# A change to a kernel

A Trainium2 kernel in raw Bass for eight cores. Each change is traced through the code before it is run; then its result is given, and at the end why.

## The inputs

From the reference program:

~~~python
kernel_name = 'mk_xattn_seq_d2_seqx_r4_d8e294'
~~~

The reference program's inputs, by name, type and shape, before any split over the cores:

~~~text
x: float32 [8, 256, 512]
ctx_2048: float32 [8, 256, 512]
L0_xattn_Wq: float32 [32, 256]
L0_xattn_bq: float32 [32]
L0_xattn_Wk: float32 [32, 256]
L0_xattn_bk: float32 [32]
L0_xattn_Wv: float32 [256, 256]
L0_xattn_bv: float32 [256]
L1_xattn_ln1_w: float32 [512]
L1_xattn_ln1_b: float32 [512]
L1_xattn_ln2_w: float32 [512]
L1_xattn_ln2_b: float32 [512]
L1_xattn_maa_x: float32 [512]
L1_xattn_maa_w1: float32 [512, 160]
L1_xattn_maa_w2: float32 [5, 32, 512]
L1_xattn_maa_stack: float32 [1, 5, 512]
L1_xattn_time_decay: float32 [512]
L1_xattn_td_w1: float32 [512, 64]
L1_xattn_td_w2: float32 [64, 512]
L1_xattn_u: float32 [32, 16, 1]
L1_xattn_Wr: float32 [512, 512]
L1_xattn_Wk: float32 [512, 512]
L1_xattn_Wv: float32 [512, 512]
L1_xattn_Wg: float32 [512, 512]
L1_xattn_Wo: float32 [512, 512]
L1_xattn_gn_w: float32 [512]
L1_xattn_gn_b: float32 [512]
L1_xattn_ffn_maa_k: float32 [512]
L1_xattn_ffn_maa_r: float32 [512]
L1_xattn_Wfk: float32 [512, 512]
L1_xattn_Wfr: float32 [512, 512]
L1_xattn_Wfv: float32 [512, 512]
~~~

## The kernel

This version passes the check below. Parts that the changes do not touch are left out, as marked.

~~~python
from contextlib import ExitStack
import concourse.bass as bass
from concourse import mybir
ALU = mybir.AluOpType
ACT = mybir.ActivationFunctionType
AX_X = mybir.AxisListType.X
F32 = mybir.dt.float32
NCORES = 8
P = 128
TOK, E = 256, 512
NH = 2
T = TOK // NH
NT = E // P
DQ = 32
H, D = 32, 16
SL = E // P
G = D // SL
DM, DD = 32, 64
NMIX = 5
# ... lines 20 to 30 stand in the diff
VECS = ["ln1_w", "ln1_b", "maa_x", "time_decay", "u", "gn_w", "gn_b", "ln2_w", "ln2_b", "ffn_k", "ffn_r"]
IDENT0 = 0
BV0 = IDENT0 + P
VEC0 = BV0 + NH
MAA0 = VEC0 + len(VECS) * SL
CONST_W = MAA0 + NMIX * SL
# ... lines 37 to 45 stand in the diff
_INS = ["wqk", "bqk", "ctx", "x", "wv", "consts", "heads", "state", "maa_w1", "maa_w2", "td_w1", "td_w2",
        "Wv", "Wk", "Wr", "Wg", "Wo", "Wfk", "Wfr", "Wfv"]
def xattn_rwkv_kernel(nc, io, out_dram):
    with ExitStack() as ctx:
        def sb(name, *shape):
# ... lines 51 to 57 stand in the diff
        consts = sb("consts", P, CONST_W)
        heads = sb("heads", P, HEADS_W)
        state_in = sb("state_in", P, STATE_W)
        maa_w1 = sb("maa_w1", P, SL, NMIX * DM)
        maa_w2a = sb("maa_w2a", P, SL, P)
# ... lines 63 to 69 left out
        vecs = {n: consts[:, VEC0 + i * SL:VEC0 + (i + 1) * SL] for i, n in enumerate(VECS)}
# ... lines 71 to 76 left out
        wait_col = sb("wait_col", P, 1)
        x_in, ctx_in = sb("x_in", P, NH, E), sb("ctx_in", P, NH, E)
        th_ffn = sb("th_ffn", P, NH, E)
# ... lines 80 to 84 left out
        inv_diag = sb("inv_diag", P, NT, P)
        x_res = sb("x_res", P, NH, E)
        xn = sb("xn", P, NH, E)
        ln_stat, ln_mv, ln_var, ln_rstd = sb("ln_stat", P, NH, 6), sb("ln_mv", P, NH, 2), sb("ln_var", P, NH), sb("ln_rstd", P, NH)
        xa, sx = sb("xa", P, SL, ROW), sb("sx", P, SL, TOK)
        h_a = sb("h_a", P, TOK)
        low_act = sb("low_act", DD + DM, TOK)
# ... lines 92 to 100 stand in the diff
        bonus = exp_T[:, 0:2, :].rearrange("p a (c t) -> p (a c) t", t=TOK)
        bonus_v = exp_T[:, 2:4, :].rearrange("p a (c t) -> p (a c) t", t=TOK)
# ... lines 103 to 110 stand in the diff
        xn2 = xn
        xc, sx2 = xa, sx
        xk2, xr2 = ctx_in[:, :, :].rearrange("p a (c t) -> p (a c) t", t=TOK), x_in[:, :, :].rearrange("p a (c t) -> p (a c) t", t=TOK)
# ... lines 114 to 125 stand in the diff
        def slots(ps):
            return ps[:, :].rearrange("p (s t) -> p s t", t=T)
        def toks(h):
            return slice(h * T, (h + 1) * T)
        w_qk, ctx_landed, w_bqk, w_v0, w_const, w_heads, w_state, w_mix = (sem(n) for n in [
            "w_qk", "ctx_landed", "w_bqk", "w_v0", "w_const", "w_heads", "w_state", "w_mix"])
        x_landed = [sem(f"x{c}_landed") for c in range(NH)]
        w_landed = {n: sem(f"{n}_landed") for n in ["Wv", "Wk", "Wr", "Wg", "Wo", "Wfk", "Wfr", "Wfv"]}
        spread_ready = sem("spread_ready")
        vrep_landed = [sem(f"vrep{gp}_landed") for gp in range(G // GP)]
        out_stored = sem("out_stored")
        consts_set = sem("consts_set")
        q_filled, k_filled, q_ready, k_ready_a, v0_filled, vT_ready = sem("q_filled"), sem("k_filled"), sem("q_ready"), sem("k_ready_a"), sem("v0_filled"), sem("vT_ready")
        scores_filled, max_ready, exp_ready, sum_inv_ready = sem("scores_filled"), sem("max_ready"), sem("exp_ready"), sem("sum_inv_ready")
        attn_ready, attnT_filled = sem("attn_ready"), sem("attnT_filled")
        attnT_ready = [sem(f"attnT{n}_ready") for n in range(NT)]
        attn_filled, x_mid_ready = sem("attn_filled"), sem("x_mid_ready")
# ... lines 143 to 157 stand in the diff
        mean_filled, centred, sq_ready, var_filled, gstd_ready, grstd_ready = (sem(n) for n in [
            "mean_filled", "centred", "sq_ready", "var_filled", "gstd_ready", "grstd_ready"])
        weighted, normed, gated, wo_filled, x1_ready = (sem(n) for n in ["weighted", "normed", "gated", "wo_filled", "x1_ready"])
        gate_b_ready, wfk_x_ready = sem("gate_b_ready"), sem("wfk_x_ready")
        sx2_scaled = sem("sx2_scaled")
        shift_diff_ready, shift_filled, sx2_first_ready = sem("shift_diff_ready"), sem("shift_filled"), sem("sx2_first_ready")
        neg_mean2_ready, mean2_scaled = sem("neg_mean2_ready"), sem("mean2_scaled")
        stat2_ready, mv2_ready, lvar2_ready, lrstd2_ready, xn2_ready = (sem(n) for n in [
            "stat2_ready", "mv2_ready", "lvar2_ready", "lrstd2_ready", "xn2_ready"])
        fk1_filled = sem("fk1_filled")
# ... lines 168 to 181 stand in the diff
            return bank[FRONT_BANKS[h, use]]
        def filled(h, use):
            return AT[h, use] + 1
# ... lines 185 to 190 stand in the diff
        @block.sync
        def _(sp):
            def load(dst, src, s):
                sp.dma_start(dst, src).then_inc(s, 16)
# ... lines 195 to 224 left out
        W_MIX = 16 * 5
        CONSTS_SET = 4
        @block.tensor
        def _(pe):
            mm = nc.tensor.matmul
# ... lines 230 to 237 left out
            def attention_scores():
# ... lines 239 to 250 left out
                for n in range(NT):
                    rows = slice(n * DQ, (n + 1) * DQ)
# ... lines 253 to 276 left out
            def claim(h, use):
                ps = FRONT_BANKS[h, use]
                before = [u for u in FRONT[:AT[h, use]] if FRONT_BANKS[u] == ps]
                if before:
                    pe.wait_ge(*drained(*before[-1]))
                return bank[ps]
            def front_xnT(h):
# ... lines 284 to 287 left out
                last.then_inc(front_filled, 1)
            def front_w1_first():
                pe.wait_ge(w_mix, W_MIX)
# ... lines 291 to 294 left out
                last.then_inc(front_filled, 1)
            def front_w1_gate():
                ps = claim(0, "w1b")
                for s in range(SL):
                    last = mm(ps[DD:DD + DM, 0:T], maa_w1[:, s, P:NMIX * DM], xx[:, s, :], start=(s == 0), stop=(s == SL - 1))
# ... lines 300 to 315 stand in the diff
                if h > 0 or f == MIX_G:
                    pe.wait_ge(hb_ready, h + 1)
                ps = slots(claim(h, f"m{f}"))
                lo = f * DM % P
                w2, hid = (maa_w2a, h_a) if f * DM < P else (maa_w2b, h_b)
                for s in range(SL):
                    last = mm(ps[:, s, :], w2[lo:lo + DM, s, :], hid[lo:lo + DM, toks(h)], start=True, stop=True)
                last.then_inc(front_filled, 1)
            def project(h, use, name, f, outs=range(SL), last_part=True):
# ... lines 325 to 330 left out
                if last_part:
                    last.then_inc(front_filled, 1)
# ... lines 333 to 338 left out
            def td_hidden(h):
# ... lines 340 to 345 left out
                last.then_inc(front_filled, 1)
            def td_out(h):
                pe.wait_ge(tw_ready, h + 1)
# ... lines 349 to 351 left out
                last.then_inc(front_filled, 1)
            def wkv_bonus(h):
                pe.wait_ge(w_heads, 16)
                pe.wait_ge(bonus_ready, h + 1)
                for s in range(SL):
                    last = mm(head_bank[:, 0:T], head_sum, bonus[:, s, toks(h)], start=(s == 0), stop=(s == SL - 1))
# ... lines 358 to 369 stand in the diff
                pe.wait_ge(bonus_v_ready, h + 1)
                mm(reduce_bank[:, :], ident, bonus_v[:, :, toks(h)], start=False, stop=False)
            def head_means(h, src, ready, ps, done):
                for s in range(SL):
                    pe.wait_ge(ready, h * SL + s // PAIR * PAIR + PAIR)
                    last = mm(ps, head_mean, src[:, s, toks(h)], start=(s == 0), stop=(s == SL - 1))
                last.then_inc(done, 1)
            def token_sum(ps, x, w, slots_of, first, last, cols=slice(0, E)):
                for s in slots_of:
                    done = mm(ps[:, cols], x[:, s], w[:, s, cols], start=(first and s == slots_of[0]), stop=(last and s == slots_of[-1]))
# ... lines 380 to 387 stand in the diff
                pe.wait_ge(w_landed["Wo"], 16)
                pe.wait_ge(gate_b_ready, (h + 1) * SL)
                token_sum(wo_bank, gate_b[:, :, toks(h)], w_tok["Wo"], slots_of, False, False, cols)
            def back_wo(h):
# ... lines 392 to 395 left out
            def back_xcT(h):
                pe.wait_ge(xn2_ready, h + 1)
                for s in range(SL):
                    last = nc.tensor.transpose(slots(xcT_bank)[:, s, :], xn2[:, h, s * P:(s + 1) * P], ident)
# ... lines 400 to 406 stand in the diff
            def back_fk(outs):
                pe.wait_ge(w_landed["Wfk"], 16)
                ps = slots(claim(0, "fk"))
                pe.wait_ge(xc_ready, 1 + SL)
                for o in outs:
                    for w, x in ((w_proj["Wfk"], xc[:, :, 1:HROW]), (wfk_x, sx2[:, :, toks(0)])):
                        if o == 0 and w is wfk_x:
                            pe.wait_ge(sx2_ready, SL)
# ... lines 415 to 418 left out
                if outs[-1] == SL - 1:
                    last.then_inc(front_filled, 1)
            def back_fk_by_slot():
                for s in range(SL):
                    pe.wait_ge(xk2_ready, s + 1)
                    for o in range(SL):
                        if s == 0 and o == 0:
                            pe.wait_ge(relu_ready, 1)
                        last = mm(fk_bank[o][:, 0:T], w_proj["Wfk"][:, s, o, :], xk2[:, s, toks(1)], start=(s == 0), stop=(s == SL - 1))
                        if s == SL - 1:
# ... lines 429 to 434 stand in the diff
                pe.wait_ge(w_landed["Wfv"], 16)
                pe.wait_ge(kk_ready, (h + 1) * SL)
# ... lines 437 to 442 stand in the diff
                if slots_of[-1] == SL - 1:
                    last.then_inc(fv_filled, 1)
            pe.wait_ge(consts_set, 1)
# ... lines 446 to 528 left out
        def _(dve):
# ... lines 530 to 558 left out
            def normalise(dst, h, mean, inv_std, done):
                v.tensor_scalar(dst[:, h, :].rearrange("p (s g h) -> p h g s", s=SL, g=G), x_res[:, h, :].rearrange("p (h g s) -> p h g s", s=SL, g=G),
                                mean, inv_std, ALU.subtract, ALU.mult).then_inc(done, 1)
            def front_ln(h):
# ... lines 563 to 567 left out
                v.tensor_scalar(ln_var[:, h:h + 1], ln_mv[:, h, 1:2], EPS, None, ALU.add).then_inc(lvar_ready, 1)
# ... lines 569 to 571 left out
            def front_tokens(h):
                dve.wait_ge(w_const, 16)
                dve.wait_ge(xa_prev_ready, 1)
                for s in range(SL):
                    now = xa[:, s, h * T + 1:(h + 1) * T + 1]
                    dve.wait_ge(xa_ready, s + 1)
# ... lines 578 to 587 stand in the diff
                else:
                    dve.wait_ge(front_filled, filled(h, f"m{f}"))
                    ps = slots(front_bank(h, f"m{f}"))
                    for s in range(SL):
                        last = v.scalar_tensor_tensor(xm[f][:, s, :], ps[:, s, :], maa_stack[:, f, s:s + 1], sx[:, s, toks(h)], ALU.add, ALU.mult)
                    last.then_inc(mixed[f], 1)
                if h > 0 and f == MIX_W:
                    return
                dve.wait_ge(mixed[f], h + 1)
                v.tensor_tensor(xm[f][:, :, :], xm[f][:, :, :], xa[:, :, h * T + 1:(h + 1) * T + 1], ALU.add).then_inc(xm_ready[f], 1)
            def wkv_bonus(h):
                dve.wait_ge(k_ready, KEYS_READY[h])
                dve.wait_ge(ru_ready, (h + 1) * SL)
                v.tensor_tensor(bonus[:, :, toks(h)], bonus[:, :, toks(h)], k_sb[:, :, toks(h)], ALU.mult).then_inc(bonus_ready, 1)
            def wkv_bonus_v(h):
# ... lines 603 to 646 stand in the diff
                m_row = mean_of.unsqueeze(1).to_broadcast([P, PAIR, T])
                for q in range(0, SL, PAIR):
                    v.tensor_tensor(y[:, q:q + PAIR, toks(h)], y[:, q:q + PAIR, toks(h)], m_row, ALU.subtract).then_inc(centred, PAIR)
            def back_weight(h):
                dve.wait_ge(gate_w_ready, (h + 1) * SL)
                dve.wait_ge(centred, (h + 1) * SL)
                v.tensor_tensor(yw[:, :, toks(h)], y[:, :, toks(h)], gate_w[:, :, toks(h)], ALU.mult).then_inc(weighted, 1)
            def back_scale(h):
# ... lines 655 to 659 left out
                for s in range(0, SL, step):
                    r_row = rstd[:, toks(h)].unsqueeze(1).to_broadcast([P, step, T])
                    v.tensor_tensor(yw[:, s:s + step, toks(h)], yw[:, s:s + step, toks(h)], r_row, ALU.mult).then_inc(normed, step)
# ... lines 663 to 673 left out
            def back_keys(h):
                for s in range(SL):
                    now, n = xc[:, s, h * T + 1:(h + 1) * T + 1], h * SL + s + 1
# ... lines 677 to 680 left out
            def back_receptance(h):
                now = xc[:, :, h * T + 1:(h + 1) * T + 1]
                if h == 0:
                    dve.wait_ge(sx2_scaled, SL)
                    v.tensor_tensor(xr2[:, :, toks(h)], xr2[:, :, toks(h)], now, ALU.add).then_inc(xr2_ready, SL)
                    return
                dve.wait_ge(sx2_ready, (h + 1) * SL)
                for s in range(SL):
                    v.scalar_tensor_tensor(xr2[:, s, toks(h)], sx2[:, s, toks(h)], vecs["ffn_r"][:, s:s + 1], now[:, s, :], ALU.mult, ALU.add).then_inc(xr2_ready, 1)
            def back_out(h):
                dve.wait_ge(th_ffn_ready, h + 1)
                for c, cols in enumerate(FV_COLS):
                    n = h * len(FV_COLS) + c + 1
                    dve.wait_ge(fv_filled, n)
                    v.scalar_tensor_tensor(th_ffn[:, h, cols], th_ffn[:, h, cols], 1.0, fv_bank[c][:, 0:cols.stop - cols.start], ALU.add, ALU.mult).then_inc(gated_ffn, 1)
                    dve.wait_ge(gated_ffn, n)
                    v.scalar_tensor_tensor(x_res[:, h, cols], th_ffn[:, h, cols], 0.5, x_res[:, h, cols], ALU.mult, ALU.add).then_inc(out_ready, 1)
# ... lines 698 to 704 stand in the diff
            front_ln(0)
            front_ln_apply(0)
            attention_residual(1)
# ... lines 708 to 712 left out
            front_ln_apply(1)
            mix(0, MIX_R)
            wkv_kv(0, 0)
# ... lines 716 to 768 stand in the diff
            back_scale(1)
            back_ln(1)
            back_ln_apply(1)
# ... lines 772 to 776 left out
        def _(act):
            a = nc.scalar.activation
            def attention_inputs():
                act.wait_ge(consts_set, CONSTS_SET)
                a(wait_col[:, :], half_neg[:, :], ACT.Exp)
                act.wait_ge(w_bqk, 16)
                act.wait_ge(k_filled, 1)
                a(k_rep, k_bank[:, :], ACT.Identity, bias=bqk[:, 1:2]).then_inc(k_ready_a, 1)
# ... lines 785 to 787 left out
            def value_copy(c):
                act.wait_ge(v0_filled, 2 * c + 2)
                a(vT[:, 2 * c:2 * c + 2, :].rearrange("p m c -> p (m c)"), value_bank[c][:, :], ACT.Copy).then_inc(vT_ready, 1)
            def attn_copy(n):
                act.wait_ge(attnT_filled, n + 1)
                a(exp_T[:, n, :], attnT_bank[n][:, :], ACT.Copy).then_inc(attnT_ready[n], 1)
            def front_prev():
                act.wait_ge(w_state, 16)
                a(xa[:, :, 0], prev_att, ACT.Copy).then_inc(xa_prev_ready, 1)
            def front_xa(h):
                act.wait_ge(front_filled, filled(h, "xnT"))
                ps = slots(front_bank(h, "xnT"))
                for s in range(SL):
                    a(xa[:, s, h * T + 1:(h + 1) * T + 1], ps[:, s, :], ACT.Identity, bias=vecs["ln1_b"][:, s:s + 1], scale=vecs["ln1_w"][:, s:s + 1]).then_inc(xa_ready, 1)
            def front_h(h):
                act.wait_ge(front_filled, filled(h, "w1"))
# ... lines 804 to 810 stand in the diff
            def td_hidden(h):
                act.wait_ge(front_filled, filled(h, "td1"))
# ... lines 813 to 827 stand in the diff
            def spread(g):
                act.wait_ge(front_filled, filled(0, f"spread{g}"))
                a(vrep[:, g, :, toks(0)], slots(front_bank(0, f"spread{g}")), ACT.Copy).then_inc(spread_ready, 1)
            def first_keys(use, some):
                act.wait_ge(front_filled, filled(0, use))
                a(k_sb[:, some, toks(0)], slots(front_bank(0, use))[:, some, :], ACT.Copy).then_inc(k_ready, 1)
            def front_gate(h):
                act.wait_ge(front_filled, filled(h, "g"))
                a(gate[:, :, toks(h)], slots(front_bank(h, "g")), ACT.Silu).then_inc(gate_ready, 1)
            def gate_affine(h):
                act.wait_ge(gate_ready, h + 1)
                act.wait_ge(front_filled, filled(1, "w1"))
                for s in range(SL):
                    a(gate_w[:, s, toks(h)], gate[:, s, toks(h)], ACT.Copy, scale=vecs["gn_w"][:, s:s + 1]).then_inc(gate_w_ready, 1)
# ... lines 842 to 844 left out
            def wkv_finish(h):
                act.wait_ge(reduced, (h + 1) * SL)
                for q in range(0, SL, PAIR):
                    a(y[:, q:q + PAIR, toks(h)], slots(reduce_bank)[:, q:q + PAIR, :], ACT.Copy).then_inc(y_ready, PAIR)
            def back_x1(h):
                act.wait_ge(stat2_ready, h + 1)
                a(x_res[:, h, :], wo_bank[:, :], ACT.Copy).then_inc(x1_ready, 1)
# ... lines 852 to 857 left out
            def back_gstd(h):
                act.wait_ge(var_filled, h + 1)
                a(rstd[:, toks(h)], var_of, ACT.Sqrt, bias=eps_col[:, 0:1]).then_inc(gstd_ready, 1)
            def mix_bias(h, f):
                act.wait_ge(front_filled, filled(h, f"m{f}"))
# ... lines 863 to 874 stand in the diff
                for s in range(SL):
                    a(wfk_x[:, s], w_proj["Wfk"][:, s], ACT.Copy, scale=vecs["ffn_k"][:, s:s + 1]).then_inc(wfk_x_ready, 1)
            def back_apply(h):
                act.wait_ge(mv2_ready, h + 1)
                a(ln2_neg_mean[:, :], ln2_mv[:, h, 0:1], ACT.Copy, scale=-1.0).then_inc(neg_mean2_ready, 1)
                act.wait_ge(neg_mean2_ready, 1)
                act.wait_ge(lrstd2_ready, h + 1)
                a(ln2_shift[:, :], ln2_neg_mean[:, :], ACT.Copy, scale=ln2_rstd[:, h:h + 1]).then_inc(mean2_scaled, 1)
                act.wait_ge(mean2_scaled, 1)
                a(xn2[:, h, :].rearrange("p (s g h) -> p h g s", s=SL, g=G), wo_bank[:, :].rearrange("p (h g s) -> p h g s", s=SL, g=G),
                  ACT.Identity, bias=ln2_shift[:, 0:1], scale=ln2_rstd[:, h:h + 1]).then_inc(xn2_ready, 1)
            def back_shift(h):
                act.wait_ge(shift_filled, h + 1)
                for s in range(SL):
                    a(sx2[:, s, h * T + 1:(h + 1) * T], slots(shift_bank)[:, s, 1:T], ACT.Copy, scale=vecs["ln2_w"][:, s:s + 1]).then_inc(sx2_ready, 1)
            def back_scale_shift(h):
                act.wait_ge(sx2_ready, (h + 1) * SL)
                act.wait_ge(sx2_first_ready, 1)
# ... lines 893 to 898 stand in the diff
            def back_xc(h):
                act.wait_ge(xcT_filled, h + 1)
                if h == 0:
                    a(xc[:, :, 0], prev_ffn, ACT.Copy).then_inc(xc_ready, 1)
# ... lines 903 to 905 left out
            def back_kk(h):
                if h == 0:
                    act.wait_ge(front_filled, filled(h, "fk"))
                    a(kk[h], slots(front_bank(h, "fk")), ACT.Relu).then_inc(relu_ready, 1)
                    act.wait_ge(relu_ready, 1)
                    a(kk[h], kk[h], ACT.Square).then_inc(kk_ready, SL)
                    return
                for o in range(SL):
                    act.wait_ge(fk1_filled, o + 1)
                    a(kk[h][:, o, :], fk_bank[o][:, 0:T], ACT.Relu).then_inc(relu_ready, 1)
                    act.wait_ge(relu_ready, 1 + o + 1)
                    a(kk[h][:, o, :], kk[h][:, o, :], ACT.Square).then_inc(kk_ready, 1)
            def back_th(h):
                act.wait_ge(fr_filled, h + 1)
                act.wait_ge(weighted, NH)
                a(th_ffn[:, h, :], fr_bank[h][:, :], ACT.Tanh, scale=0.5).then_inc(th_ffn_ready, 1)
# ... lines 922 to 924 left out
            value_copy(0)
            attention_exp(2)
            attention_exp(3)
# ... lines 928 to 934 stand in the diff
            first_keys("k0", slice(0, 1))
            td_hidden(0)
            spread(0)
# ... lines 938 to 942 left out
            td_rate(0, 1)
            td_decay(0, 1)
            first_keys("k", slice(1, SL))
# ... lines 946 to 954 stand in the diff
            mix_bias(1, MIX_V)
            mix_bias(1, MIX_K)
            td_decay(0, 3)
# ... lines 958 to 964 left out
            evacuate(1, "k", k_sb, k_ready)
            for s in range(SL):
                td_rate(1, s)
# ... lines 968 to 976 stand in the diff
            td_decay(1, 2)
            td_decay(1, 3)
            back_x1(0)
# ... lines 980 to 996 left out
        def _(pool):
            g_ = nc.gpsimd
            def ln_power(h, var, rstd_col, lvar_s, lrstd_s):
                pool.wait_ge(lvar_s, h + 1)
                g_.tensor_tensor(rstd_col[:, h:h + 1], var[:, h:h + 1], half_neg[:, 0:1], ALU.pow).then_inc(lrstd_s, 1)
            def row0(h, c):
                s, gp = divmod(c, G // GP)
                freed = h * NCH + c - NS
                if freed >= 0:
                    pool.wait_ge(reduced, freed // (G // GP) + 1)
                if h > 0:
# ... lines 1008 to 1016 stand in the diff
                g_.tensor_scalar(exp_n[:, n, :], exp_n[:, n, :], sum_inv[:, n:n + 1], 1.0, ALU.mult, ALU.mult).then_inc(attn_ready, 1)
            for h in range(NH):
                ln_power(h, ln_var, ln_rstd, lvar_ready, lrstd_ready)
            pool.wait_ge(w_const, 16)
# ... lines 1021 to 1037 stand in the diff
    import concourse.bacc as bacc
    from concourse import mybir as _mybir
    from concourse.bass_utils import run_bass_kernel_spmd as run
    def t(name):
# ... lines 1042 to 1073 left out
    for core in range(NCORES):
        c = context[core]
        states = c[2:2 + D].reshape(H, G, SL * D).swapaxes(0, 1).reshape(P, SL * D)
# ... lines 1077 to 1084 left out
~~~

## The check

Each version is built for the chip and then run in the instruction-level simulator with its race detector on. The run must end, and the outputs must be finite and agree with the reference within bounds. A version can fail by a data race, a semaphore race, a deadlock, NaN or inf, wrong values, a read of memory that it has not written, or a refusal by the build. The simulator fills memory that was never written with NaN and refuses most reads of bytes that still belong to an earlier tile.

## Change 1, to the kernel above

~~~diff
--- before.py
+++ after.py
@@ -20,11 +20,14 @@
 MIX_K, MIX_W, MIX_V, MIX_R, MIX_G = range(NMIX)
 ROW = TOK + 1
 HROW = T + 1
+NO_DECAY = 200.0
+DVE_KV = 2
+SROWS = 4
 PAIR = 2
 GP = 2
 CROWS = GP * SL
 NCH = SL * G // GP
-NS = 6
+NS = 8
 EPS = 1e-5
 LAST_COLS = 160
 FILL = 256
@@ -37,9 +40,9 @@
 HEADS_W = H + 2 * P
 STATE_W = SL * D + 2 * SL
 FRONT_BANKS = {(0, "xnT"): 0, (0, "w1"): 1, (0, "m2"): 2, (0, "m0"): 0, (0, "m1"): 6, (0, "m3"): 5, (0, "v"): 1, (0, "k0"): 3, (0, "td1"): 0,
-               (0, "spread0"): 4, (0, "spread1"): 6, (0, "td2"): 1, (0, "spread2"): 2, (0, "spread3"): 4, (0, "k"): 0, (1, "xnT"): 3,
-               (0, "w1b"): 5, (0, "r"): 6, (0, "m4"): 5, (1, "w1"): 2, (1, "m2"): 0, (1, "m0"): 6, (0, "g"): 1, (1, "m1"): 2, (1, "v"): 0, (1, "m3"): 6,
-               (1, "td1"): 2, (1, "k"): 0, (1, "td2"): 6, (1, "r"): 0, (1, "m4"): 2, (1, "g"): 1, (0, "fk"): 0}
+               (0, "spread0"): 4, (0, "spread1"): 6, (0, "td2"): 3, (0, "spread2"): 2, (0, "spread3"): 4, (0, "k"): 0, (1, "xnT"): 2,
+               (0, "w1b"): 6, (0, "r"): 7, (0, "m4"): 0, (1, "w1"): 2, (1, "m2"): 6, (1, "m0"): 0, (0, "g"): 2, (1, "m1"): 6, (1, "v"): 0, (1, "m3"): 2,
+               (1, "td1"): 6, (1, "k"): 0, (1, "td2"): 6, (1, "r"): 2, (1, "m4"): 0, (1, "g"): 0, (0, "fk"): 0}
 FRONT = list(FRONT_BANKS)
 AT = {use: i for i, use in enumerate(FRONT)}
 FILLS = {"load": 4, "ln": 1, "shift": 2, "h": 1}
@@ -51,7 +54,7 @@
             return ctx.enter_context(nc.sbuf_tensor(name, list(shape), F32))
         def sem(name):
             return ctx.enter_context(nc.semaphore(name))
-        states = sb("states", P, NS, CROWS, HROW)
+        states = sb("states", P, NS, CROWS, T)
         wqk = states[:, 0:1, :, :].rearrange("p b r t -> p (b r t)")[:, 0:NH * 2 * P].rearrange("p (c d) -> p c d", d=2 * P)
         bqk = sb("bqk", P, 2)
         wv = sb("wv", P, NH, TOK)
@@ -92,9 +95,10 @@
         tw, h_b = low_act[0:DD], low_act[DD:DD + DM]
         xm = [sb(f"xm{f}", P, SL, T) for f in range(NMIX)]
         xx = xm[MIX_G]
-        rate = inv_diag
-        k_sb, v_sb, r_sb, gate = (sb(n, P, SL, TOK) for n in ["k_sb", "v_sb", "r_sb", "gate"])
-        decay = sb("decay", P, SL, CROWS, HROW)
+        rate = sb("rate", P, NH, SL, HROW)
+        k_sb, v_sb, gate = (sb(n, P, SL, TOK) for n in ["k_sb", "v_sb", "gate"])
+        xx1 = sb("xx1", P, SL, T)
+        last_decay, last_kv = sb("last_decay", P, SL), sb("last_kv", P, SL, D)
         vrep = sb("vrep", P, G, SL, TOK)
         exp_n = vrep[:, 0:2, :, :].rearrange("p g s t -> p (g s t)").rearrange("p (n m) -> p n m", m=E)
         carry = sb("carry", P, NCH, CROWS)
@@ -103,8 +107,6 @@
         y = xn[:, :, :].rearrange("p a (c t) -> p (a c) t", t=TOK)
         sq, rstd = vT, wv[:, 0, :]
         gate_w, gate_b, yw = th_ffn[:, :, :].rearrange("p a (c t) -> p (a c) t", t=TOK), bonus, bonus_v
-        th_flat = th_ffn[:, :, :].rearrange("p a n -> p (a n)")
-        maa_w1x = [th_flat[:, s * NMIX * DM:(s + 1) * NMIX * DM] for s in range(SL - 1)] + [ctx_in[:, 0, 0:NMIX * DM]]
         wfk_x = w_proj["Wv"]
         ln2_stat, ln2_mv, ln2_var, ln2_rstd = sb("ln2_stat", P, NH, 6), sb("ln2_mv", P, NH, 2), sb("ln2_var", P, NH), sb("ln2_rstd", P, NH)
         ln2_neg_mean, ln2_shift = sb("ln2_neg_mean", P, 1), sb("ln2_shift", P, 1)
@@ -114,12 +116,12 @@
         shift_diff = xk2[:, 2, 0:T]
         kk = [inv_diag[:, :, :], exp_sum[:, :].rearrange("p (s t) -> p s t", t=T)]
         bank = [ctx.enter_context(nc.psum_tensor(f"bank{i}", [P, 512], F32)) for i in range(8)]
-        reduce_bank, head_bank, wo_bank, xcT_bank, fill_bank = bank[3], bank[4], bank[5], bank[6], bank[7]
-        w1_bank = reduce_bank
+        reduce_bank, head_bank, wo_bank, xcT_bank, fill_bank = bank[3], bank[4], bank[7], bank[6], bank[7]
+        decay_bank = (bank[1], bank[5])
         mean_of, var_of = head_bank[:, T:2 * T], xcT_bank[:, 0:T]
-        fr_bank, fv_bank = (bank[2], xcT_bank), (bank[7], bank[2])
-        fk_bank = (bank[0], bank[1], bank[3], bank[4])
-        shift_bank = bank[2]
+        fr_bank, fv_bank = (bank[0], xcT_bank), (bank[5], bank[1])
+        fk_bank = (bank[2], bank[7], bank[3], bank[4])
+        shift_bank = wo_bank
         FV_COLS = (slice(0, E - LAST_COLS), slice(E - LAST_COLS, E))
         q_bank, k_bank, out_bank, value_bank = bank[0], bank[1], (bank[4], bank[5]), (bank[6], bank[7])
         score_bank, attnT_bank = bank[2:6], bank[0:4]
@@ -143,15 +145,16 @@
         front_filled = sem("front_filled")
         stat_ready, mv_ready, lvar_ready, lrstd_ready, xn_ready = (sem(n) for n in ["stat_ready", "mv_ready", "lvar_ready", "lrstd_ready", "xn_ready"])
         xa_prev_ready = sem("xa_prev_ready")
-        xa_ready, sx_ready, w1x_ready = sem("xa_ready"), sem("sx_ready"), sem("w1x_ready")
+        xa_ready, sx_ready, sx1_ready, sx1_scaled, xx1_ready = (sem(n) for n in ["xa_ready", "sx_ready", "sx1_ready", "sx1_scaled", "xx1_ready"])
         xx_ready, ha_ready, hb_ready = sem("xx_ready"), sem("ha_ready"), sem("hb_ready")
         mixed = [sem(f"mixed{f}") for f in range(NMIX)]
         ru_ready = sem("ru_ready")
         mix_biased = [sem(f"mix{f}_biased") for f in range(NMIX)]
         xm_ready = [sem(f"xm{f}_ready") for f in range(NMIX)]
-        tw_ready, rate_ready, decay_ready = sem("tw_ready"), sem("rate_ready"), sem("decay_ready")
-        k_ready, v_ready, r_ready = sem("k_ready"), sem("v_ready"), sem("r_ready")
+        tw_ready, rate_ready, decay_ready, last_decay_ready = sem("tw_ready"), sem("rate_ready"), sem("decay_ready"), sem("last_decay_ready")
+        k_ready, v_ready = sem("k_ready"), sem("v_ready")
         gate_ready, gate_w_ready = sem("gate_ready"), sem("gate_w_ready")
+        pool_kv_ready, last_kv_ready = sem("pool_kv_ready"), sem("last_kv_ready")
         kv_ready, row0_ready, scanned, carried, prod_ready, reduced = (sem(n) for n in [
             "kv_ready", "row0_ready", "scanned", "carried", "prod_ready", "reduced"])
         bonus_ready, bonus_filled, bonus_v_ready, y_ready = sem("bonus_ready"), sem("bonus_filled"), sem("bonus_v_ready"), sem("y_ready")
@@ -168,14 +171,20 @@
         xcT_filled, xc_ready, sx2_ready, xk2_ready, xr2_ready = (sem(n) for n in ["xcT_filled", "xc_ready", "sx2_ready", "xk2_ready", "xr2_ready"])
         relu_ready, kk_ready, fr_filled, th_ffn_ready, fv_filled, gated_ffn, out_ready = (sem(n) for n in [
             "relu_ready", "kk_ready", "fr_filled", "th_ffn_ready", "fv_filled", "gated_ffn", "out_ready"])
-        DRAINED = {"xnT": (xa_ready, SL), "w1": (ha_ready, 1), "w1b": (hb_ready, 1), "v": (v_ready, 1), "k0": (k_ready, 1), "r": (ru_ready, SL),
+        DRAINED = {"xnT": (xa_ready, SL), "w1": (ha_ready, 1), "w1_1": (hb_ready, 2), "w1b": (hb_ready, 1), "v": (v_ready, 1), "k0": (k_ready, 1), "r": (ru_ready, SL),
                    "td1": (tw_ready, 1), "td2": (rate_ready, SL), "g": (gate_ready, 1), "fk": (relu_ready, 1)}
         DRAINED.update({f"m{f}": (mixed[f], 1) for f in range(NMIX)})
         DRAINED.update({f"spread{g}": (spread_ready, g + 1) for g in range(G)})
         KEYS_READY = (2, 3)
+        MIXES = [f"m{f}" for f in range(NMIX)]
         def drained(h, use):
             if use == "k":
                 return k_ready, KEYS_READY[h]
+            if use == "w1" and h > 0:
+                return DRAINED["w1_1"]
+            if use in MIXES and biased(h, MIXES.index(use)):
+                f = MIXES.index(use)
+                return mix_biased[f], (h + 1 - FIRST_BIASED[f]) * SL
             s, per = DRAINED[use]
             return s, (h + 1) * per
         def front_bank(h, use):
@@ -185,6 +194,12 @@
         def buf(h, c):
             return (h * NCH + c) % NS
         FIRST_BIASED = [1, 1, 1, 1, 0]
+        def kv_operands(h, c):
+            s, gp = divmod(c, G // GP)
+            now = slice(h * T, (h + 1) * T - 1)
+            v_rows = vrep[:, gp * GP:(gp + 1) * GP, :, now].rearrange("p g s t -> p (g s) t")
+            k_row = k_sb[:, s, now].unsqueeze(1).to_broadcast([P, CROWS, T - 1])
+            return states[:, buf(h, c), :, 1:T], v_rows, k_row
         def biased(h, f):
             return h >= FIRST_BIASED[f]
         block = ctx.enter_context(nc.Block())
@@ -300,16 +315,12 @@
                 last.then_inc(front_filled, 1)
             def front_w1(h):
                 pe.wait_ge(w_mix, W_MIX)
-                wide = claim(h, "w1")
-                parts = ((wide[:, 0:T], 0, P), (w1_bank[DD:DD + DM, 0:T], P, NMIX * DM))
-                pe.wait_ge(w1x_ready, SL)
-                for s in range(SL):
-                    pe.wait_ge(xa_ready, NH * SL)
-                    for ps, lo, hi in parts:
-                        mm(ps, maa_w1[:, s, lo:hi], xa[:, s, h * T + 1:(h + 1) * T + 1], start=(s == 0), stop=False)
-                    pe.wait_ge(sx_ready, h * SL + s + 1)
-                    for ps, lo, hi in parts:
-                        last = mm(ps, maa_w1x[s][:, lo:hi], sx[:, s, toks(h)], start=False, stop=(s == SL - 1))
+                ps = claim(h, "w1")
+                pe.wait_ge(xx1_ready, 1)
+                for s in range(SL):
+                    mm(ps[:, 0:T], maa_w1[:, s, 0:P], xx1[:, s, :], start=(s == 0), stop=(s == SL - 1))
+                for s in range(SL):
+                    last = mm(ps[DD:DD + DM, T:2 * T], maa_w1[:, s, P:NMIX * DM], xx1[:, s, :], start=(s == 0), stop=(s == SL - 1))
                 last.then_inc(front_filled, 1)
             def mix(h, f):
                 pe.wait_ge(ha_ready, h + 1)
@@ -358,12 +369,15 @@
                 last.then_inc(bonus_filled, 1)
             def wkv_reduce(h, s):
                 pe.wait_ge(w_heads, 16)
-                if s == 0 and h > 0:
-                    pe.wait_ge(y_ready, h * SL)
+                if s == 0:
+                    if h > 0:
+                        pe.wait_ge(y_ready, h * SL)
+                    else:
+                        pe.wait_ge(rate_ready, SL)
                 for g in range(G):
                     if g % GP == 0:
                         pe.wait_ge(prod_ready, h * NCH + (s * G + g) // GP + 1)
-                    rows = states[:, buf(h, s * G // GP + g // GP), (g % GP) * SL:(g % GP + 1) * SL, 0:T]
+                    rows = states[:, buf(h, s * G // GP + g // GP), (g % GP) * SL:(g % GP + 1) * SL, :]
                     last = mm(reduce_bank[H * g:H * (g + 1), :], red, rows, start=(s == 0), stop=(s == SL - 1))
                 last.then_inc(reduced, 1)
             def wkv_bonus_out(h):
@@ -380,8 +394,7 @@
                 return done
             def back_residual(h):
                 if h > 0:
-                    pe.wait_ge(xn2_ready, h)
-                pe.wait_ge(gate_ready, 1)
+                    pe.wait_ge(sx2_ready, h * SL)
                 pe.wait_ge(x_mid_ready, h + 1)
                 mm(wo_bank[:, :], ident, x_res[:, h, :], start=True, stop=False)
             def back_bias(h, slots_of, cols=slice(0, E)):
@@ -400,7 +413,7 @@
                 last.then_inc(xcT_filled, 1)
             def back_shift(h):
                 pe.wait_ge(shift_diff_ready, 1)
-                pe.wait_ge(mixed[MIX_G], NH)
+                pe.wait_ge(xn2_ready, h + 1)
                 for s in range(SL):
                     last = mm(slots(shift_bank)[:, s, 1:T], xn2[:, h, s * P:(s + 1) * P], shift_diff[:, 1:T], start=True, stop=True)
                 last.then_inc(shift_filled, 1)
@@ -429,6 +442,8 @@
                             last.then_inc(fk1_filled, 1)
             def back_fr(h):
                 pe.wait_ge(w_landed["Wfr"], 16)
+                if h == 0:
+                    pe.wait_ge(relu_ready, 1)
                 pe.wait_ge(xr2_ready, (h + 1) * SL)
                 token_sum(fr_bank[h], xr2[:, :, toks(h)], w_tok["Wfr"], range(SL), True, True).then_inc(fr_filled, 1)
             def back_fv(h, c, slots_of=range(SL)):
@@ -437,6 +452,8 @@
                 pe.wait_ge(th_ffn_ready, 1)
                 if h > 0:
                     pe.wait_ge(gated_ffn, (h - 1) * len(FV_COLS) + c + 1)
+                else:
+                    pe.wait_ge(scanned, NH * NCH * GP)
                 cols = FV_COLS[c]
                 for s in slots_of:
                     last = mm(fv_bank[c][:, 0:cols.stop - cols.start], kk[h][:, s], w_tok["Wfv"][:, s, cols], start=(s == 0), stop=(s == SL - 1))
@@ -578,10 +595,9 @@
                     v.tensor_tensor(sx[:, s, toks(h)], xa[:, s, h * T:(h + 1) * T], now, ALU.subtract).then_inc(sx_ready, 1)
                     dve.wait_ge(sx_ready, s + 1)
                     v.scalar_tensor_tensor(xx[:, s, :], sx[:, s, toks(h)], vecs["maa_x"][:, s:s + 1], now, ALU.mult, ALU.add).then_inc(xx_ready, 1)
-            def front_shift(h):
-                dve.wait_ge(xa_ready, (h + 1) * SL)
-                v.tensor_tensor(sx[:, :, toks(h)], xa[:, :, h * T:(h + 1) * T], xa[:, :, h * T + 1:(h + 1) * T + 1], ALU.subtract).then_inc(sx_ready, SL)
             def mix(h, f):
+                if h > 0:
+                    dve.wait_ge(sx1_ready, 1)
                 if biased(h, f):
                     dve.wait_ge(mix_biased[f], (h + 1 - FIRST_BIASED[f]) * SL)
                     v.tensor_tensor(xm[f][:, :, :], xm[f][:, :, :], sx[:, :, toks(h)], ALU.mult).then_inc(mixed[f], 1)
@@ -603,44 +619,38 @@
                 dve.wait_ge(bonus_filled, h + 1)
                 c_row = head_bank[:, 0:T].unsqueeze(1).to_broadcast([P, SL, T])
                 v.tensor_tensor(bonus_v[:, :, toks(h)], v_sb[:, :, toks(h)], c_row, ALU.mult).then_inc(bonus_v_ready, 1)
-            def wkv_kv(h, c, n=1):
+            def wkv_kv(h, c):
                 s, gp = divmod(c, G // GP)
-                if c == 0:
-                    dve.wait_ge(k_ready, 1 if h == 0 else KEYS_READY[h])
-                if h == 0 and s == 1:
-                    dve.wait_ge(k_ready, KEYS_READY[h])
-                if c < G // GP:
-                    if h == 0:
-                        dve.wait_ge(spread_ready, GP * (gp + n))
-                    else:
-                        for landed in vrep_landed[gp:gp + n]:
-                            dve.wait_ge(landed, 16 * GP * G)
-                freed = h * NCH + c + n - 1 - NS
-                if freed >= 0:
-                    dve.wait_ge(reduced, freed // (G // GP) + 1)
-                    if freed < NCH:
-                        dve.wait_ge(carried, freed + 1)
-                v_rows = vrep[:, gp * GP:(gp + n) * GP, :, toks(h)].rearrange("p g s t -> p (g s) t")
-                k_row = k_sb[:, s, toks(h)].unsqueeze(1).to_broadcast([P, n * CROWS, T])
-                st = states[:, buf(h, c):buf(h, c) + n, :, 1:HROW].rearrange("p b r t -> p (b r) t")
-                v.tensor_tensor(st, v_rows, k_row, ALU.mult).then_inc(kv_ready, n)
+                dve.wait_ge(k_ready, 1)
+                dve.wait_ge(spread_ready, GP * (gp + 1))
+                v.tensor_tensor(*kv_operands(h, c), ALU.mult).then_inc(kv_ready, 1)
             def wkv_scan(h, c):
-                s = c // (G // GP)
-                dve.wait_ge(kv_ready, h * NCH + c + 1)
+                n = h * SL + c // (G // GP)
                 dve.wait_ge(row0_ready, h * NCH + c + 1)
-                w, st = decay[:, s, :, :].rearrange("p a t -> p (a t)"), states[:, buf(h, c), :, :].rearrange("p a t -> p (a t)")
-                pieces = GP if h == 0 and c == 0 else 1
-                for g in range(pieces):
-                    dve.wait_ge(decay_ready, (h * SL + s) * GP + (g + 1) * GP // pieces)
-                    cols = slice(g * CROWS * HROW // pieces, (g + 1) * CROWS * HROW // pieces)
-                    v.tensor_tensor_scan(st[:, cols], w[:, cols], st[:, cols], 0.0, ALU.mult, ALU.add).then_inc(scanned, GP // pieces)
+                if h * NCH + c < DVE_KV:
+                    dve.wait_ge(kv_ready, c + 1)
+                else:
+                    dve.wait_ge(pool_kv_ready, h * NCH + c + 1 - DVE_KV)
+                dve.wait_ge(decay_ready, n + 1)
+                for lo in range(0, CROWS, SROWS):
+                    st = states[:, buf(h, c), lo:lo + SROWS, :].rearrange("p a t -> p (a t)")
+                    v.tensor_tensor_scan(st, decay_bank[n % 2][:, :], st, 0.0, ALU.mult, ALU.add).then_inc(scanned, 1)
+            def wkv_carry(c):
+                s, gp = divmod(c, G // GP)
+                dve.wait_ge(scanned, GP * (c + 1))
+                dve.wait_ge(last_decay_ready, 1)
+                dve.wait_ge(last_kv_ready, 1)
+                v.scalar_tensor_tensor(carry[:, c, :], states[:, buf(0, c), :, T - 1], last_decay[:, s:s + 1],
+                                       last_kv[:, s, gp * CROWS:(gp + 1) * CROWS], ALU.mult, ALU.add).then_inc(carried, 1)
             def wkv_prod(h, c, n=1):
                 s = c // (G // GP)
                 if c == 0:
-                    dve.wait_ge(r_ready, h + 1)
+                    dve.wait_ge(ru_ready, (h + 1) * SL)
                 dve.wait_ge(scanned, GP * (h * NCH + c + n))
-                r_row = r_sb[:, s, toks(h)].unsqueeze(1).to_broadcast([P, n * CROWS, T])
-                st = states[:, buf(h, c):buf(h, c) + n, :, 0:T].rearrange("p b r t -> p (b r) t")
+                if h == 0:
+                    dve.wait_ge(carried, c + n)
+                r_row = slots(front_bank(h, "r"))[:, s, :].unsqueeze(1).to_broadcast([P, n * CROWS, T])
+                st = states[:, buf(h, c):buf(h, c) + n, :, :].rearrange("p b r t -> p (b r) t")
                 v.tensor_tensor(st, st, r_row, ALU.mult).then_inc(prod_ready, n)
             def back_centre(h):
                 dve.wait_ge(mean_filled, h + 1)
@@ -698,7 +708,7 @@
             v.memset(ones[:, :], 1.0).then_inc(consts_set, 1)
             v.memset(eps_col[:, :], EPS).then_inc(consts_set, 1)
             v.memset(half_neg[:, :], -0.5).then_inc(consts_set, 1)
-            v.memset(decay[:, :, :, 0:1], 0.0).then_inc(consts_set, 1)
+            v.memset(rate[:, :, :, 0:1], NO_DECAY).then_inc(consts_set, 1)
             dve.wait_ge(consts_set, CONSTS_SET)
             attention()
             attention_residual(0)
@@ -716,53 +726,51 @@
             wkv_scan(0, 0)
             wkv_kv(0, 1)
             wkv_scan(0, 1)
-            wkv_kv(0, 2, 2)
-            front_shift(1)
             wkv_scan(0, 2)
+            wkv_carry(0)
+            wkv_carry(1)
+            wkv_prod(0, 0, 2)
             wkv_scan(0, 3)
             wkv_bonus(0)
-            wkv_prod(0, 0, 2)
             mix(0, MIX_G)
-            wkv_kv(0, 4, 2)
+            wkv_carry(2)
+            wkv_carry(3)
+            wkv_prod(0, 2, 2)
             mix(1, MIX_V)
-            wkv_prod(0, 2, 2)
+            wkv_scan(0, 4)
             mix(1, MIX_K)
             wkv_bonus_v(0)
+            wkv_scan(0, 5)
             mix(1, MIX_W)
-            wkv_scan(0, 4)
-            wkv_scan(0, 5)
-            wkv_kv(0, 6, 2)
+            wkv_carry(4)
+            wkv_carry(5)
+            wkv_prod(0, 4, 2)
             mix(1, MIX_R)
-            wkv_prod(0, 4, 2)
             wkv_scan(0, 6)
             wkv_scan(0, 7)
-            wkv_kv(1, 0)
+            wkv_carry(6)
+            wkv_carry(7)
             wkv_prod(0, 6, 2)
-            wkv_kv(1, 1)
             wkv_scan(1, 0)
             wkv_scan(1, 1)
             back_centre(0)
-            wkv_kv(1, 2)
             back_weight(0)
             wkv_bonus(1)
             back_scale(0)
             wkv_prod(1, 0, 2)
-            wkv_kv(1, 3)
             mix(1, MIX_G)
+            wkv_scan(1, 2)
             back_ln(0)
-            wkv_scan(1, 2)
             wkv_scan(1, 3)
-            wkv_kv(1, 4, 2)
             wkv_prod(1, 2, 2)
             wkv_scan(1, 4)
             wkv_scan(1, 5)
             wkv_bonus_v(1)
             back_receptance(0)
-            wkv_kv(1, 6, 2)
             wkv_prod(1, 4, 2)
             wkv_scan(1, 6)
+            wkv_prod(1, 6)
             wkv_scan(1, 7)
-            wkv_prod(1, 6)
             wkv_prod(1, 7)
             back_centre(1)
             back_weight(1)
@@ -804,7 +812,7 @@
                 ps = front_bank(h, "w1")
                 a(h_a[:, toks(h)], ps[:, 0:T], ACT.Tanh).then_inc(ha_ready, 1)
                 if h > 0:
-                    a(h_b[:, toks(h)], w1_bank[DD:DD + DM, 0:T], ACT.Tanh).then_inc(hb_ready, 1)
+                    a(h_b[:, toks(h)], ps[DD:DD + DM, T:2 * T], ACT.Tanh).then_inc(hb_ready, 1)
             def front_h_gate():
                 act.wait_ge(front_filled, filled(0, "w1b"))
                 a(h_b[:, toks(0)], front_bank(0, "w1b")[DD:DD + DM, 0:T], ACT.Tanh).then_inc(hb_ready, 1)
@@ -813,15 +821,22 @@
                 a(tw[:, toks(h)], front_bank(h, "td1")[0:DD, 0:T], ACT.Tanh).then_inc(tw_ready, 1)
             def td_rate(h, s):
                 act.wait_ge(front_filled, filled(h, "td2"))
-                if h > 0:
-                    act.wait_ge(decay_ready, h * SL * GP)
-                a(rate[:, s, :], slots(front_bank(h, "td2"))[:, s, :], ACT.Exp, bias=vecs["time_decay"][:, s:s + 1]).then_inc(rate_ready, 1)
+                a(rate[:, h, s, 1:HROW], slots(front_bank(h, "td2"))[:, s, :], ACT.Exp, bias=vecs["time_decay"][:, s:s + 1]).then_inc(rate_ready, 1)
             def td_decay(h, s):
-                act.wait_ge(rate_ready, h * SL + s + 1)
-                if h > 0:
-                    act.wait_ge(scanned, (s + 1) * (G // GP) * GP)
-                for g in range(GP):
-                    a(decay[:, s, g * SL:(g + 1) * SL, 1:HROW], rate[:, s, :].unsqueeze(1).to_broadcast([P, SL, T]), ACT.Exp, scale=-1.0).then_inc(decay_ready, 1)
+                n = h * SL + s
+                act.wait_ge(rate_ready, n + 1)
+                if n == 1:
+                    act.wait_ge(mixed[MIX_R], 1)
+                if n >= 2:
+                    act.wait_ge(scanned, (n - 1) * (G // GP) * GP)
+                a(slots(decay_bank[n % 2]), rate[:, h, s, 0:T].unsqueeze(1).to_broadcast([P, SROWS, T]), ACT.Exp, scale=-1.0).then_inc(decay_ready, 1)
+            def td_last():
+                act.wait_ge(rate_ready, SL)
+                a(last_decay[:, :], rate[:, 0, :, T], ACT.Exp, scale=-1.0).then_inc(last_decay_ready, 1)
+            def shift_scale():
+                act.wait_ge(sx1_ready, 1)
+                for s in range(SL):
+                    a(xx1[:, s, :], sx[:, s, toks(1)], ACT.Copy, scale=vecs["maa_x"][:, s:s + 1]).then_inc(sx1_scaled, 1)
             def evacuate(h, use, dst, ready):
                 act.wait_ge(front_filled, filled(h, use))
                 a(dst[:, :, toks(h)], slots(front_bank(h, use)), ACT.Copy).then_inc(ready, 1)
@@ -863,12 +878,6 @@
                 ps = slots(front_bank(h, f"m{f}"))
                 for s in range(SL):
                     a(xm[f][:, s, :], ps[:, s, :], ACT.Identity, bias=maa_stack[:, f, s:s + 1]).then_inc(mix_biased[f], 1)
-            def mix_weights():
-                act.wait_ge(w_mix, W_MIX)
-                act.wait_ge(scores_filled, NT)
-                act.wait_ge(v0_filled, NT)
-                for s in range(SL):
-                    a(maa_w1x[s], maa_w1[:, s, :], ACT.Copy, scale=vecs["maa_x"][:, s:s + 1]).then_inc(w1x_ready, 1)
             def ffn_weights():
                 act.wait_ge(w_landed["Wfk"], 16)
                 act.wait_ge(front_filled, filled(1, "v"))
@@ -893,6 +902,7 @@
                 for s in range(SL):
                     a(xr2[:, s, toks(h)], sx2[:, s, toks(h)], ACT.Copy, scale=vecs["ffn_r"][:, s:s + 1]).then_inc(sx2_scaled, 1)
             def bonus_weight(h):
+                act.wait_ge(front_filled, filled(h, "r"))
                 ps = slots(front_bank(h, "r"))
                 for s in range(SL):
                     a(bonus[:, s, toks(h)], ps[:, s, :], ACT.Copy, scale=vecs["u"][:, s:s + 1]).then_inc(ru_ready, 1)
@@ -928,7 +938,6 @@
             value_copy(1)
             attn_copy(2)
             front_prev()
-            mix_weights()
             front_xa(0)
             front_h(0)
             evacuate(0, "v", v_sb, v_ready)
@@ -946,9 +955,10 @@
             front_xa(1)
             td_rate(0, 2)
             td_rate(0, 3)
+            td_last()
             td_decay(0, 2)
             front_h_gate()
-            evacuate(0, "r", r_sb, r_ready)
+            shift_scale()
             bonus_weight(0)
             mix_bias(0, MIX_G)
             front_h(1)
@@ -968,9 +978,8 @@
             td_decay(1, 0)
             td_decay(1, 1)
             bring_sqrt()
-            evacuate(1, "r", r_sb, r_ready)
+            bonus_weight(1)
             wkv_finish(0)
-            bonus_weight(1)
             back_square(0)
             back_gstd(0)
             mix_bias(1, MIX_G)
@@ -1008,9 +1017,29 @@
                     pool.wait_ge(carried, c + 1)
                 first = carry[:, c, :] if h > 0 else state0[:, s * D + gp * CROWS:s * D + (gp + 1) * CROWS]
                 g_.tensor_copy(states[:, buf(h, c), :, 0], first).then_inc(row0_ready, 1)
-            def keep_last(c):
-                pool.wait_ge(scanned, GP * (c + 1))
-                g_.tensor_copy(carry[:, c, :], states[:, buf(0, c), :, T]).then_inc(carried, 1)
+            def products(h, c):
+                s, gp = divmod(c, G // GP)
+                pool.wait_ge(k_ready, KEYS_READY[h])
+                if h == 0:
+                    pool.wait_ge(spread_ready, GP * (gp + 1))
+                else:
+                    pool.wait_ge(vrep_landed[gp], 16 * GP * G)
+                freed = h * NCH + c - NS
+                if freed >= 0:
+                    pool.wait_ge(reduced, freed // (G // GP) + 1)
+                g_.tensor_tensor(*kv_operands(h, c), ALU.mult).then_inc(pool_kv_ready, 1)
+            def last_products():
+                pool.wait_ge(k_ready, KEYS_READY[0])
+                pool.wait_ge(spread_ready, G)
+                v_last = vrep[:, :, :, T - 1].rearrange("p g s -> p (g s)").unsqueeze(1).to_broadcast([P, SL, D])
+                k_last = k_sb[:, :, T - 1].unsqueeze(2).to_broadcast([P, SL, D])
+                g_.tensor_tensor(last_kv[:, :, :], v_last, k_last, ALU.mult).then_inc(last_kv_ready, 1)
+            def front_shift():
+                pool.wait_ge(xa_ready, NH * SL)
+                g_.tensor_tensor(sx[:, :, toks(1)], xa[:, :, T:2 * T], xa[:, :, T + 1:2 * T + 1], ALU.subtract).then_inc(sx1_ready, 1)
+            def front_input():
+                pool.wait_ge(sx1_scaled, SL)
+                g_.tensor_tensor(xx1[:, :, :], xx1[:, :, :], xa[:, :, T + 1:2 * T + 1], ALU.add).then_inc(xx1_ready, 1)
             pool.wait_ge(consts_set, CONSTS_SET)
             for n in range(NT):
                 pool.wait_ge(sum_inv_ready, n + 1)
@@ -1021,17 +1050,27 @@
             pool.wait_ge(v0_filled, NT)
             g_.tensor_tensor(shift_diff[:, 1:T], ident[:, 0:T - 1], ident[:, 1:T], ALU.subtract).then_inc(shift_diff_ready, 1)
             pool.wait_ge(w_state, 16)
-            for c in range(NS):
+            for c in range(NCH):
                 row0(0, c)
-            for c in range(NCH):
-                keep_last(c)
-                if c + NS < NH * NCH:
-                    row0(*divmod(c + NS, NCH))
+            products(0, 2)
+            front_shift()
+            last_products()
+            products(0, 3)
+            front_input()
+            for c in range(4, NCH):
+                products(0, c)
+            for c in range(4):
+                row0(1, c)
+                products(1, c)
             ln_power(0, ln2_var, ln2_rstd, lvar2_ready, lrstd2_ready)
+            for c in range(4, 6):
+                row0(1, c)
+                products(1, c)
             pool.wait_ge(xc_ready, 1 + SL)
             g_.tensor_tensor(sx2[:, :, 0], xc[:, :, 0], xc[:, :, 1], ALU.subtract).then_inc(sx2_first_ready, 1)
-            for c in range(NCH + NS, NH * NCH):
-                row0(*divmod(c, NCH))
+            for c in range(6, NCH):
+                row0(1, c)
+                products(1, c)
             ln_power(1, ln2_var, ln2_rstd, lvar2_ready, lrstd2_ready)
 def kernel(**inputs):
     import numpy as np
~~~

### Trace

1. The hunks in order.
- Constants: `NO_DECAY = 200.0`, `DVE_KV = 2`, `SROWS = 4`, and `NS` goes from 6 to 8.
- `FRONT_BANKS` gets new banks under the same keys in the same order.
- `states` rows shrink from 129 to 128 columns.
- `decay` leaves SBUF for PSUM banks 1 and 5. `r_sb` and `maa_w1x` go. `rate`, `xx1`, `last_decay` and `last_kv` arrive.
- `wo_bank` moves to bank 7, `fr_bank` to 0/6, `fv_bank` to 5/1, `fk_bank` to 2,7,3,4, and `shift_bank` to 7.
- Semaphores are renamed and added. `drained` gains cases for w1 and for biased mixes.
- PE: a new `front_w1`, and new waits in `wkv_reduce`, `back_residual`, `back_shift`, `back_fr` and `back_fv`.
- DVE: a new scan, a new carry, products only for chunks 0 and 1, r read from PSUM, and a new call order.
- ACT: decay written to PSUM, plus `td_last` and `shift_scale`.
- Pool: `products`, `last_products`, `front_shift`, `front_input`.

2. Space. `states` goes from 6·8·129·4 = 24768 to 8·8·128·4 = 32768 bytes. `decay` frees 16512 and `r_sb` frees 4096. `rate` adds 4128, `xx1` 2048, and the small buffers 16 and 256. The total falls. `wqk` takes 512 columns of buffer 0, which holds 8·128 = 1024, so the alias still fits.

3. Is the recurrence still right? With `rate[:, h, s, 1:HROW]` holding tokens 0..127, `td_decay` reads `0:T`, so position t uses the rate of token t−1. `kv_operands` puts the product of token t−1 at `1:T`. Position 0 uses exp(−200), which is 0 in fp32, so each row restarts from its row0 value. The memset to `NO_DECAY` covers both h and is behind `CONSTS_SET`. The scan takes 4·128 = 512 columns on both operands. `wkv_carry` computes state[127]·exp(−rate[T]) + kv[127], the value that column T used to hold. `last_kv` indexes 4 × 16, and `gp * CROWS` picks 8 of the 16. The values agree.

4. Scan counts. Each chunk adds 8/4 = 2 = GP to `scanned`. `td_decay` n waits `(n - 1) * 4`: n=2 waits 4 (chunks 0 and 1, the users of bank 1), n=3 waits 8, and n=7 waits 24 (chunks through (1,3)). The bank being rewritten was last used by group n−2, which those counts cover. n=0 writes bank 1 after ACT itself evacuated v there. n=1 writes bank 5 after `mixed[MIX_R]` 1, the read of (0,"m3"). PE comes back to 5 and 1 in `back_fv`, behind `scanned` 32.

5. Front bank claims, run by hand.
- Bank 2: m2, spread2 (mixed), (1,xnT) (spread 3), (1,w1) (xa 8), (0,g) (hb 2), (1,m3) (gate 1), (1,r) (mix3_biased 4).
- Bank 6: w1b waits spread 2. (1,m2) waits hb 1. (1,m1) waits mix2_biased 4. td1 waits mix1_biased 4. td2 waits tw 2.
- Bank 0: (0,m4) waits k 2. (1,m0) waits mix4_biased 4. v waits mix0_biased 4. k waits v 2. (1,m4) waits k 3. g waits mix4_biased 8. fk waits gate 2.
- Bank 3: td2 waits k 1. `wkv_reduce(0,0)` waits `rate_ready` 4.
Every reader is covered. The new case `(h + 1 - FIRST_BIASED[f]) * SL` waits for ACT's reads themselves, because ACT, not DVE, drains those banks.

6. `front_w1`: can two groups in one bank damage each other? The first group finishes all four slots before the second starts at `ps[DD:DD+DM, T:2*T]`. By the Trainium skill's PSUM page a `first_mm` clears bits, not data, so the finished sums stay.

7. r read in PSUM by `wkv_prod`. One PSUM input plus one SBUF input is legal, and likewise for the scan. ACT reads the same bank in `bonus_weight`, and two engines reading one bank collide by that page. DVE waits `ru_ready` (h+1)·SL, after all four ACT reads. (1,"r") in bank 2 is next overwritten by `fk_bank[0]`, behind `xk2_ready`, which DVE produces after its last product.

8. (0,"r") in bank 7: who overwrites it? `back_residual(0)` writes `wo_bank` with only `x_mid_ready`, and the fills write `fill_bank`. DVE reads until `wkv_prod(0, 6, 2)`. The order that protects this is PE program order behind `wkv_reduce(0, 3)`, which waits `prod_ready` 8. The PE call list is left out, so this stays open. The names in `FILLS` (load, ln, shift, h) suggest places before r.

9. Bank 7 as `shift_bank`. `back_shift` waits `xn2_ready`, after ACT's reads of `wo_bank` (`back_x1` and `back_apply`, in order). `back_residual(1)` waits `sx2_ready` 4. That count comes from `back_shift(0)`, so PE must issue the shift earlier. The call list is left out. `fk_bank[1]` is also bank 7: a back_shift(1) could overlap it. The only printed trace of one is the `h` argument, while `sx2_first_ready` is counted once. The printed lines do not show such a call.

10. Pool products. `pool_kv_ready`: chunk (0,2) waits 1. (0,7) waits 6. (1,0) waits 7, and the queue has issued six for h=0 before it. (1,7) waits 14, which equals 6+8. `row0(1,c)` has freed = c and waits `reduced` c//2+1 and `carried` c+1. `products(1,c)` repeats the `reduced` wait. Columns 0 and 1:T are disjoint, so the Q7 overlap warning does not bite. Between `front_shift` and `front_input` the value passes through ACT, with a wait on `sx1_scaled`.

11. Does anything overwrite state before it is carried? `wkv_prod(0, c, 2)` waits `carried` c+2, for instance 2 at first and 8 last. Each carry precedes its product in the DVE list.

12. Deadlock walk.
- DVE reaches `wkv_carry(0)`, which needs `td_last` and `last_products`. ACT runs `td_last` before `td_decay(0, 2)`, which needs `scanned` 4, already given. Pool needs `xa_ready` 8 from `front_xa(1)`, earlier on ACT.
- `wkv_prod(0, 0, 2)` needs `bonus_weight(0)`, behind `shift_scale`, which needs Pool's `front_shift` only.
- `td_decay(0, 3)` needs `scanned` 8, from `wkv_scan(0, 3)`, which needs Pool `products(0,3)`. That one does not wait for ACT's later work.
- `td_decay(1, 1)` needs 16. `wkv_scan(0, 7)` precedes everything on DVE that needs `wkv_finish(0)`.
- `td_decay(1, 3)` needs 24. DVE has `back_ln(0)` before `wkv_scan(1, 3)`, and `back_x1(0)` waits for its statistics, not the reverse.
- Pool's `ln_power(0)` sits before `row0(1,4)`, and DVE gives `lvar2_ready` before it needs chunk 4.
- `back_fv(0)` waits `scanned` 32, but `th_ffn_ready` already needs `weighted` 2, later on DVE.
No cycle in the printed lines.

13. `back_fr(0)` writes bank 0, where (0,"fk") sits, behind `relu_ready` 1. PE must issue `back_fk` first. ACT's Relu reads that bank and the wait covers it.

14. Weighing: the printed changes close on counts, banks and values. What remains is PE issue order in omitted lines: residual(0) against the r reads in bank 7, and residual(1) against shift(0). The riskiest new access is DVE's long read of r in bank 7. The printed line nearest to closing it is `pe.wait_ge(prod_ready, ...)` in `wkv_reduce`. The forecast is a pass; a bank race would be the likeliest failure.

Verdict before the run: it passes the check (chance of passing: 74 in 100).

### Result

The version passed the check. It also gave the right result on a Trainium2 chip.

## Why change 1 passed

A near version failed with a data race:

~~~text
PsumBankConflict: PSUM bank conflict (core 0): DVE READ(bank7) and the earlier Activation READ(bank7) both use PSUM bank 7, partitions 0-31, and nothing orders them: the earlier instruction is Activation instruction #44 and engine DVE is only synchronized with Activation instructions through #34.
Prior Instruction I-1213 : ACT Activation out=[dt.float32@exp_T_set+768:[[2048, 128], [1, 128]]] in=[dt.float32@bank7_set+384:[[512, 128], [1, 128]], 0, dt.float32@consts_set+149:[[194, 128], [1, 1]], 0] func=ActivationFunctionType.Copy  update:S[ru_ready]++1
[cut]
~~~

From that version to this one:

~~~diff
--- before.py
+++ after.py
@@ -646,5 +646,5 @@
                 s = c // (G // GP)
                 if c == 0:
-                    dve.wait_ge(front_filled, filled(h, "r"))
+                    dve.wait_ge(ru_ready, (h + 1) * SL)
                 dve.wait_ge(scanned, GP * (h * NCH + c + n))
                 if h == 0:
~~~

The risky change is that r is no longer copied to SBUF. `bonus_weight` on ACT and `wkv_prod` on DVE both read the projection straight from `front_bank(h, "r")`, which is bank 7 for h = 0 and bank 2 for h = 1. The PSUM skill page says two engines on one bank and quadrant collide even when both only read, so having the data filled is not enough.

`dve.wait_ge(ru_ready, (h + 1) * SL)` keeps it right. `bonus_weight` increments `ru_ready` once per slot, so DVE starts at 4 for h = 0 and 8 for h = 1, after the last ACT read of that half.

The near version waited on `front_filled, filled(h, "r")`, which orders DVE after PE only. Its message names an ACT read at `bank7_set+384`, slot 3, writing offset 768 of `exp_T` with `update:S[ru_ready]++1`: the fourth copy of `bonus_weight(0)`. DVE was synchronized with ACT only through #34, while that copy is #44. The DVE reader's instruction is not shown; it is likely `wkv_prod(0, 0, 2)`. For h = 1 the near version already had the order: `wkv_bonus(1)` waits `ru_ready` 8 and stands before `wkv_prod(1, 0, 2)` in the DVE list. For h = 0, `wkv_bonus(0)` comes only after `wkv_prod(0, 0, 2)`, so the changed line is what orders that pair.

The trace in hindsight. The forecast was right. Step 7 decided it: it names the ACT and DVE reads of one bank as a collision and closes them with `ru_ready` (h+1)·SL, exactly the line the near version lacks. Step 7's order of `xk2_ready` after the last product, step 8's order in bank 7, step 9's shift and residual order and step 13's `back_fk` before `back_fr` rest on left-out lines. Step 8 also guesses from the names in `FILLS`. The pass settles those doubts for the simulator: no unordered pair was reported in banks 7, 2 or 0, and no deadlock. Step 14 names DVE's long read of r in bank 7 as riskiest but weighs it against PE's later writes; the near run shows that the DVE wait against ACT was the sharper place.

To carry over. When a change drops an SBUF copy and lets a second engine read a PSUM bank directly, check that its wait covers the other engine's last read of that bank, not only the matmul that filled it.
